# A change to a kernel

A Trainium2 kernel in raw Bass. Each change is traced through the code before it is run; then its result is given, and at the end why.

## The inputs

From the reference program:

~~~python
kernel_name = 'mk_adj_resnorm_d2_adj_r2_de5e19'
_drawn_inputs = setup_inputs
def setup_inputs(seed: int=0):
    np.random.seed(seed)
    _w = jnp.asarray
    def _rec_inputs():
        import jax
        import jax.numpy as jnp
        _gk = jax.random.key(seed)
        x = -9.806e-05 + 1 * jax.random.normal(jax.random.fold_in(_gk, 1), (2048, 64), jnp.float32)
        _a = jax.random.bernoulli(jax.random.fold_in(_gk, 2), 0.000976562, (2048, 2048))
        _af = _a.astype(jnp.float32)
        adj = _af
        return (x, adj)
    x, adj = _rec_inputs()
    def _L0_gnn_setup():
        import jax, jax.numpy as jnp
        import numpy as np
        N, D_IN, D_OUT = (4096, 64, 64)
        MAX_NEIGH = 100
        DECAY = 0.5
        key = jax.random.key(seed)
        k1, k2, k3, k4 = jax.random.split(key, 4)
        stdv = 1.0 / np.sqrt(D_OUT)
        inputs = {'input': jax.random.normal(k1, (N, D_IN), dtype=jnp.float32), 'adj': jax.random.randint(k2, (N, N), 0, 2).astype(jnp.float32), 'weight': jax.random.uniform(k3, (D_IN, D_OUT), minval=-stdv, maxval=stdv, dtype=jnp.float32), 'bias': jax.random.uniform(k4, (D_OUT,), minval=-stdv, maxval=stdv, dtype=jnp.float32)}
        return inputs
    _L0_gnn_all = _L0_gnn_setup()
    _L0_gnn_in = {k: v for k, v in _L0_gnn_all.items() if k in ('weight', 'bias')}
    del _L0_gnn_all
    def _L1_gnn_setup():
        import jax, jax.numpy as jnp
        import numpy as np
        N, D_IN, D_OUT = (8192, 64, 64)
        AVG_DEG = 32.0
        L2_EPS = 1e-12
        key = jax.random.key(seed)
        kx, ka, kw, kb = jax.random.split(key, 4)
        X = jax.random.normal(kx, (N, D_IN), dtype=jnp.float32)
        adj = (jax.random.uniform(ka, (N, N)) < AVG_DEG / N).astype(jnp.float32)
        bound = 1.0 / np.sqrt(2 * D_IN)
        W = jax.random.uniform(kw, (2 * D_IN, D_OUT), dtype=jnp.float32, minval=-bound, maxval=bound)
        b = jax.random.uniform(kb, (D_OUT,), dtype=jnp.float32, minval=-bound, maxval=bound)
        return {'X': X, 'adj': adj, 'W': W, 'b': b}
    _L1_gnn_all = _L1_gnn_setup()
    _L1_gnn_in = {k: v for k, v in _L1_gnn_all.items() if k in ('W', 'b')}
    del _L1_gnn_all
    return {'x': x, 'adj': adj, 'L0_gnn_weight': _L0_gnn_in['weight'], 'L0_gnn_bias': _L0_gnn_in['bias'], 'L1_gnn_W': _L1_gnn_in['W'], 'L1_gnn_b': _L1_gnn_in['b']}
def setup_inputs(seed=0):
    import zlib
    import numpy as np
    out = dict(_drawn_inputs(seed))
    spreads = {}
    factors = {'L1_gnn_b': 3.942}
    for name, (base, spread) in spreads.items():
        noise = np.random.default_rng([zlib.crc32(name.encode()), seed]).standard_normal(out[name].shape)
        drawn = base * np.exp(spread * noise) if base else spread * noise
        out[name] = jnp.asarray(drawn.astype(out[name].dtype))
    for name, factor in factors.items():
        out[name] = (out[name] * factor).astype(out[name].dtype)
    return out
~~~

## The kernel

This version passes the check below.

~~~python
from contextlib import ExitStack
import concourse.bass as bass
from concourse import mybir
P = 128
N, D = 2048, 64
NB = N // P
PARTS = 3
PD = PARTS * D
CH = 512
RT = CH // P
PAIRS = N // (2 * CH)
QB = 4
UNITS = 2 * NB // QB
RING = 8
WRING = 4
LAG = 3
PT = 2 * RT
SECOND = NB
FINISH = SECOND + LAG + 1
TS = 256
NEIGH = 100
EXP1 = 128
LN_EPS = 1e-5
SS_MIN = 1e-24
GENERAL_STEPS = (12, 20)
SUP_SCALE = 2.0 ** (127 - NEIGH)
BATCHES = [(0, 2), (2, 3), (3, 4)]
LAYER1 = [(0, 0), (0, 1), (1, 0), (0, 2), (0, 3), (1, 1), (2, 0), (0, 4), (1, 2), (2, 1), (0, 5), (1, 3), (2, 2),
          (1, 4), (2, 3), (1, 5), (2, 4), (2, 5)]
LAST = len(BATCHES) - 1
X1_BLOCK = NB - 4 - LAG - 1
LOOKS = {i: [] for i in range(2 * NB)}
for k in range(2 * NB):
    LOOKS[min(max(k, 4 + k // 2 if k < 8 else k), 2 * NB - 1)].append(k)
ALU = mybir.AluOpType
ACT = mybir.ActivationFunctionType
AX_X = mybir.AxisListType.X
F32 = mybir.dt.float32
BF16 = mybir.dt.bfloat16
I16 = mybir.dt.int16
I32 = mybir.dt.int32
def build(nc, x, adj, w0, b0, w1, b1, out):
    with ExitStack() as ctx:
        def sb(name, shape, dt):
            return ctx.enter_context(nc.sbuf_tensor(name, shape, dt))
        def psum(name, shape, dt):
            return ctx.enter_context(nc.psum_tensor(name, shape, dt))
        def sem(name):
            return ctx.enter_context(nc.semaphore(name))
        stage = sb("stage", [P, RING, RT, QB * P], F32)
        adjT = sb("adjT", [P, NB, N], BF16)
        wts = sb("wts", [P, 2, WRING, CH], BF16)
        xs = sb("xs", [P, NB, D], F32)
        xb = sb("xb", [P, NB, D], F32)
        xT = sb("xT", [P, NB // 2, P], F32)
        sup32 = sb("sup32", [P, NB, D], F32)
        left32 = sb("left32", [P, NB, D], F32)
        sup = sb("sup", [P, NB, PD], BF16)
        x1 = sb("x1", [P, NB, D], F32)
        x1T = sb("x1T", [P, PT // 2, P], F32)
        yu = sb("yu", [P, NB, 2, D], F32)
        ysp = sb("ysp", [P, NB, PD + 2], BF16)
        suffix = sb("suffix", [P, P], BF16)
        rest = sb("rest", [P, P], BF16)
        ident16 = sb("ident16", [P, P], BF16)
        ident32 = sb("ident32", [P, P], F32)
        wd0 = sb("wd0", [P, 2, D], F32)
        wd1 = sb("wd1", [P, 2, 2, D], F32)
        b0row = sb("b0row", [P, D], F32)
        b1row = sb("b1row", [P, D], F32)
        t0 = sb("t0", [P, 2 * PT, D], F32)
        t1 = sb("t1", [P, 2 * PT, D], F32)
        t2 = sb("t2", [P, 2 * PT, D], F32)
        var = sb("var", [P, 2, 2 * PT], F32)
        root = sb("root", [P, 2, 2 * PT], F32)
        small = sb("small", [P, 4, 2 * PT], F32)
        outs = sb("outs", [P, NB, D], F32)
        verdict = sb("verdict", [P, CH * 2], BF16)
        odd = sb("odd", [P, SECOND * 2], F32)
        odd_sum = sb("odd_sum", [P, 1], F32)
        ones = sb("ones", [P, 1], F32)
        weighted = sb("weighted", [P, 1], I32)
        def over_stage(k):
            return stage[:, k, :, :].rearrange("p r n -> p (r n)")
        g_adj, g_keep, g_decay, g_wts, g_opT, g_least = (over_stage(k) for k in (0, 1, 2, 4, 5, 6))
        g_ends = stage[:, 3, 0, 0:1]
        g_decay1 = stage[:, 2:4, :, :].rearrange("p k r n -> p (k r n)")[:, 1:N + 1]
        g_y = over_stage(7)[:, 0:NB * (D + 2)].rearrange("p (t n) -> p t n", t=NB)
        g_sup = left32
        acc = psum("acc", [P, PT, TS], F32)
        tmp = psum("tmp", [P, 2, CH], F32)
        cnt = psum("cnt", [P, 2, CH], F32)
        agg = [cnt[:, :, :].rearrange("p b (h n) -> p (b h) n", h=2), acc[:, 0:RT, :], acc[:, RT:PT, :],
               tmp[:, :, :].rearrange("p b (h n) -> p (b h) n", h=2)]
        x_loaded = [sem(f"x_loaded{h}") for h in range(2)]
        w0_loaded = sem("w0_loaded")
        par_loaded = sem("par_loaded")
        adj_loaded = [sem(f"adj_loaded{i}") for i in range(RING)]
        wd_zeroed = sem("wd_zeroed")
        zeroed = sem("zeroed")
        ident32_ready = sem("ident32_ready")
        consts = sem("consts")
        xT_done = sem("xT_done")
        xT_ready = sem("xT_ready")
        sup_done = sem("sup_done")
        sup_steps = sem("sup_steps")
        sup_left = sem("sup_left")
        xb_ready = sem("xb_ready")
        act_warm = sem("act_warm")
        resid = sem("resid")
        y_cast = sem("y_cast")
        y_left = sem("y_left")
        biased = sem("biased")
        scale_ready = sem("scale_ready")
        norm_ready = sem("norm_ready")
        dev_ready = sem("dev_ready")
        scaled = sem("scaled")
        added = sem("added")
        last_added = sem("last_added")
        squared = sem("squared")
        normed = sem("normed")
        summed = sem("summed")
        centred = sem("centred")
        spreads = sem("spreads")
        sup_ready = sem("sup_ready")
        tmp_full = sem("tmp_full")
        tmp_read = {e: sem(f"tmp_read_{e}") for e in ("dve", "act")}
        cnt_done = [sem(f"cnt_done{i}") for i in range(2)]
        w_ready = [sem(f"w_ready{i}") for i in range(2)]
        w_used = [sem(f"w_used{i}") for i in range(2)]
        acc_read = sem("acc_read")
        x1_ready = sem("x1_ready")
        y_ready = sem("y_ready")
        diag_ready = sem("diag_ready")
        agg_done = sem("agg_done")
        chain = sem("chain")
        to_root = sem("to_root")
        rooted = sem("rooted")
        out_ready = {e: sem(f"out_ready_{e}") for e in ("pool", "dve")}
        looked = sem("looked")
        odd_ready = sem("odd_ready")
        weighted_ready = sem("weighted_ready")
        g_start = sem("g_start")
        g_loaded = sem("g_loaded")
        g_operand = sem("g_operand")
        g_turned = sem("g_turned")
        g_turned_read = sem("g_turned_read")
        g_product = sem("g_product")
        g_done = sem("g_done")
        g_chain = sem("g_chain")
        g_to_root = sem("g_to_root")
        g_rooted = sem("g_rooted")
        g_x1 = sem("g_x1")
        g_y_done = sem("g_y_done")
        g_stored = sem("g_stored")
        stored = sem("stored")
        groups = [(p, NB // 2 - 1 - k, c) for p in range(PAIRS) for k in range(NB // 2) for c in range(2)]
        fills = []
        for i, g in enumerate(groups):
            if i == FINISH + 5:
                fills += [("x1T", 0)]
            if i == FINISH + 6:
                fills += [("yu", 0, 0), ("yu", 0, 1)]
            fills.append(("adj", g))
        fills += [("odd",), ("x1T", 1), ("yu", 1, 0), ("yu", 1, 1)]
        number = {f: i for i, f in enumerate(fills)}
        reader = ["act" if f in (("x1T", 0), ("yu", 0, 0), ("yu", 0, 1), ("yu", 1, 1)) else "dve" for f in fills]
        def wait_read(eng, n):
            eng.wait_ge(tmp_read[reader[n]], reader[:n + 1].count(reader[n]))
        def unit(p, bp, c):
            return p * UNITS + (NB // QB - 1 - bp // 2) * 2 + c
        def nth(p, b):
            return p * NB + NB - 1 - b
        x_v = x.rearrange("(t p) d -> p t d", p=P)
        out_v = out.rearrange("(t p) d -> p t d", p=P)
        adj_v = adj.rearrange("(c r p) (q n) -> c q p r n", r=RT, p=P, n=QB * P)
        block = ctx.enter_context(nc.Block())
        @block.sync
        def _(sp):
            for h in (1, 0):
                sp.dma_start(xs[:, h * PT:(h + 1) * PT, :], x_v[:, h * PT:(h + 1) * PT, :]).then_inc(x_loaded[h], 16)
            for p in range(PAIRS):
                for q in range(NB // QB):
                    for c in range(2):
                        u = p * UNITS + 2 * q + c
                        if u >= RING:
                            v = u - RING
                            old = (v // UNITS, 2 * (NB // QB - 1 - v % UNITS // 2), v % 2)
                            sp.wait_ge(tmp_full, number[("adj", old)] + 1)
                            sp.wait_ge(looked, groups.index(old) + 1)
                        sp.dma_start(stage[:, u % RING, :, :],
                                     adj_v[2 * p + c, NB // QB - 1 - q]).then_inc(adj_loaded[u % RING], 16)
            for g, (first, end) in enumerate(BATCHES):
                v = slice(RT * first, RT * end)
                sp.wait_ge(out_ready["pool" if g < LAST else "dve"], g + 1 if g < LAST else 1)
                sp.dma_start(out_v[:, v, :], outs[:, v, :]).then_inc(stored, 16)
            sp.wait_ge(stored, 16 * len(BATCHES))
            sp.wait_ge(weighted_ready, 1)
            with sp.If(sp.value_load(weighted[0:1, 0:1]) > 0):
                sp.wait_ge(g_start, 1)
                for layer in range(2):
                    with sp.Fori(0, NB) as t:
                        n = t + layer * NB
                        sp.wait_ge(g_done, n + 1)
                        sp.dma_start(g_adj, adj[bass.ds(t * P, P), :]).then_inc(g_loaded, 16)
                        if layer == 1:
                            sp.wait_ge(g_done, n + 2)
                            sp.dma_start(out[bass.ds(t * P, P), :], outs[:, 0, :]).then_inc(g_stored, 16)
                sp.wait_ge(g_stored, 16 * (NB + 1))
        @block.gpsimd
        def _(pool):
            nc.gpsimd.memset(ident32[:], 0.0).then_inc(zeroed, 1)
            nc.gpsimd.memset(ident16[:], 0.0).then_inc(zeroed, 1)
            nc.gpsimd.memset(suffix[:], -float(EXP1)).then_inc(zeroed, 1)
            nc.gpsimd.memset(rest[:], -float(EXP1)).then_inc(zeroed, 1)
            def select(t, op, fill, s=1):
                return nc.gpsimd.affine_select(out=t[:, :], in_=t[:, :], compare_op=op, fill=fill, base=0,
                                               pattern=[[-s, P]], channel_multiplier=s)
            pool.wait_ge(zeroed, 4)
            select(ident32, ALU.not_equal, 1.0).then_inc(ident32_ready, 1)
            select(ident16, ALU.not_equal, 1.0).then_inc(consts, 1)
            pool.wait_ge(consts, 1)
            select(suffix, ALU.is_ge, 0.0).then_inc(consts, 1)
            select(rest, ALU.is_ge, 0.0, -1).then_inc(consts, 1)
            pool.wait_ge(consts, 3)
            select(suffix, ALU.not_equal, float(EXP1 * NEIGH)).then_inc(consts, 1)
            select(rest, ALU.not_equal, -float(EXP1 * (NEIGH + 1))).then_inc(consts, 1)
            nc.gpsimd.memset(ysp[:, :, PD:PD + 2], 1.0).then_inc(consts, 1)
            pool.wait_ge(par_loaded, 16 * 6)
            for h in range(2):
                pool.wait_ge(x_loaded[h], 16)
            nc.gpsimd.tensor_tensor(xb[:, :, :], xs[:, :, :], b0row[:, :].unsqueeze(1).to_broadcast([P, NB, D]),
                                    ALU.add).then_inc(xb_ready, 1)
            for p in range(PAIRS):
                if p == 0:
                    pool.wait_ge(xb_ready, 1)
                    pool.wait_ge(acc_read, 2)
                    nc.gpsimd.tensor_tensor(t0[:, 0:PT, :], t0[:, 0:PT, :], xb[:, 0:PT, :], ALU.add).then_inc(resid, 1)
                for c in range(2):
                    pool.wait_ge(cnt_done[c], (p + 1) * NB)
                for b in range(p * PT, (p + 1) * PT):
                    d = adjT[:, b, b * P:(b + 1) * P]
                    nc.gpsimd.tensor_tensor(d, d, ident16[:, :], ALU.add).then_inc(diag_ready, 1)
                for h in range(2):
                    wait_read(pool, number[("yu", p, h)])
                u = yu[:, p * PT:(p + 1) * PT, 1, :]
                nc.gpsimd.tensor_tensor(u, u, b1row[:, :].unsqueeze(1).to_broadcast([P, PT, D]),
                                        ALU.add).then_inc(biased, 1)
                if p == 0:
                    w, y = slice(0, PT), yu[:, 0:PT, 0, :]
                    pool.wait_ge(y_cast, 1)
                    nc.gpsimd.tensor_tensor(left32[:, w, :], y, ysp[:, w, 0:D], ALU.subtract).then_inc(y_left, 1)
                    pool.wait_ge(y_cast, 2)
                    nc.gpsimd.tensor_tensor(ysp[:, w, 2 * D:3 * D], left32[:, w, :], ysp[:, w, D:2 * D],
                                            ALU.subtract).then_inc(y_ready, 1)
            pool.wait_ge(biased, PAIRS)
            for g, step in LAYER1:
                v = slice(RT * BATCHES[g][0], RT * BATCHES[g][1])
                if g == LAST:
                    continue
                w = v.stop - v.start
                if step == 0:
                    pool.wait_ge(scale_ready, g + 1)
                    nc.gpsimd.tensor_tensor(t0[:, v, :], t0[:, v, :],
                                            small[:, 3, v].unsqueeze(2).to_broadcast([P, w, D]),
                                            ALU.mult).then_inc(scaled, 1)
                    pool.wait_ge(scaled, g + 1)
                    nc.gpsimd.tensor_tensor(t0[:, v, :], t0[:, v, :], yu[:, v, 1, :], ALU.add).then_inc(added, 1)
                if step == 2:
                    pool.wait_ge(norm_ready, g + 1)
                    nc.gpsimd.tensor_tensor(t0[:, v, :], t1[:, v, :],
                                            small[:, 3, v].unsqueeze(2).to_broadcast([P, w, D]),
                                            ALU.mult).then_inc(normed, 1)
                    pool.wait_ge(normed, g + 1)
                    nc.gpsimd.tensor_tensor(t0[:, v, :], t0[:, v, :], x1[:, v, :], ALU.add).then_inc(summed, 1)
                if step == 5:
                    pool.wait_ge(dev_ready, g + 1)
                    nc.gpsimd.tensor_tensor(outs[:, v, :], t2[:, v, :],
                                            small[:, 3, v].unsqueeze(2).to_broadcast([P, w, D]),
                                            ALU.mult).then_inc(out_ready["pool"], 1)
        @block.scalar
        def _(act):
            act.wait_ge(wd_zeroed, 2)
            for h in range(2):
                act.dma_start(wd0[h * D:(h + 1) * D, h, :], w0).then_inc(w0_loaded, 16)
            nc.scalar.activation(root[0:D, 1, 0:1], wd0[0:D, 1, 0:1], ACT.Sqrt).then_inc(act_warm, 1)
            act.dma_start(b0row[:, :], b0.partition_broadcast(P)).then_inc(par_loaded, 16)
            act.dma_start(b1row[:, :], b1.partition_broadcast(P)).then_inc(par_loaded, 16)
            for h in range(2):
                act.dma_start(wd1[h * D:(h + 1) * D, h, 0, :], w1[D:2 * D, :]).then_inc(par_loaded, 16)
                act.dma_start(wd1[h * D:(h + 1) * D, h, 1, :], w1[0:D, :]).then_inc(par_loaded, 16)
            for k, h in enumerate((1, 0)):
                act.wait_ge(xT_done, k + 1)
                nc.scalar.copy(xT[:, 4 * h:4 * h + 4, :],
                               acc[:, 2 * h:2 * h + 2, :].rearrange("p a (b n) -> p (a b) n", n=P)).then_inc(xT_ready, 1)
            for k, h in enumerate((1, 0)):
                v = slice(h * PT, (h + 1) * PT)
                act.wait_ge(sup_done, k + 1)
                nc.scalar.activation(sup32[:, v, :], acc[:, 4 + 2 * h:6 + 2 * h, :].rearrange("p a (b d) -> p (a b) d", d=D),
                                     ACT.Copy, scale=SUP_SCALE).then_inc(sup_steps, 1)
                act.wait_ge(sup_steps, 3 * k + 1)
                nc.scalar.copy(sup[:, v, 0:D], sup32[:, v, :]).then_inc(sup_steps, 1)
                act.wait_ge(sup_left, k + 1)
                nc.scalar.copy(sup[:, v, D:2 * D], left32[:, v, :]).then_inc(sup_steps, 1)
            def take_root(n, k, v):
                act.wait_ge(to_root, n + 1)
                nc.scalar.activation(root[:, k, v], var[:, k, v], ACT.Sqrt).then_inc(rooted, 1)
            def act_bank(f):
                return tmp[:, number[f] % 2, :]
            def take_products(p, h):
                t = p * PT + h * RT
                act.wait_ge(tmp_full, number[("yu", p, h)] + 1)
                nc.scalar.copy(yu[:, t:t + RT, :, :],
                               act_bank(("yu", p, h)).rearrange("p (t s d) -> p t s d", t=RT, s=2))\
                    .then_inc(tmp_read["act"], 1)
            for p in range(PAIRS):
                for b in reversed(range(NB)):
                    for c in range(2):
                        n = nth(p, b)
                        act.wait_ge(cnt_done[c], n + 1)
                        if n >= WRING:
                            act.wait_ge(w_used[c], n - WRING + 1)
                        nc.scalar.activation(wts[:, c, b % WRING, :].bitcast(I16), cnt[:, c, :],
                                             ACT.Relu).then_inc(w_ready[c], 1)
                        if p == 1 and b == X1_BLOCK - 1 and c == 0:
                            take_products(0, 0)
                            take_products(0, 1)
                    if p == 1 and b == NB - 3 - LAG:
                        take_root(0, 0, slice(0, PT))
                    if p == 1 and b == X1_BLOCK:
                        act.wait_ge(tmp_full, number[("x1T", 0)] + 1)
                        nc.scalar.copy(x1T[:, :, :], act_bank(("x1T", 0)).rearrange("p (k n) -> p k n", k=4))\
                            .then_inc(tmp_read["act"], 1)
                    if p == 1 and b == X1_BLOCK - 1:
                        for h in range(2):
                            wait_read(act, number[("yu", 0, h)])
                        nc.scalar.copy(ysp[:, 0:PT, 0:D], yu[:, 0:PT, 0, :]).then_inc(y_cast, 1)
                    if p == 1 and b == X1_BLOCK - 3:
                        act.wait_ge(y_left, 1)
                        nc.scalar.copy(ysp[:, 0:PT, D:2 * D], left32[:, 0:PT, :]).then_inc(y_cast, 1)
            take_root(1, 0, slice(0, PT))
            take_products(1, 1)
            n = 2
            for g, step in LAYER1:
                v = slice(RT * BATCHES[g][0], RT * BATCHES[g][1])
                if step == 0:
                    if g < LAST:
                        act.wait_ge(added, g + 1)
                    else:
                        act.wait_ge(last_added, 1)
                    nc.scalar.activation(t1[:, v, :], t0[:, v, :], ACT.Relu).then_inc(squared, 1)
                    act.wait_ge(squared, 2 * g + 1)
                    nc.scalar.activation(t2[:, v, :], t1[:, v, :], ACT.Square).then_inc(squared, 1)
                if step == 1 or step == 4:
                    take_root(n, 1 if step == 1 else 0, v)
                    n += 1
                if step == 3:
                    act.wait_ge(centred, g + 1)
                    nc.scalar.activation(t1[:, v, :], t2[:, v, :], ACT.Square).then_inc(spreads, 1)
            act.wait_ge(weighted_ready, 1)
            with act.If(act.value_load(weighted[0:1, 0:1]) > 0):
                with act.Fori(0, 3 * NB) as n:
                    act.wait_ge(g_to_root, n + 1)
                    nc.scalar.activation(root[:, 0, 0:1], var[:, 0, 0:1], ACT.Sqrt).then_inc(g_rooted, 1)
        @block.vector
        def _(dve):
            steps = [0]
            def link(ins):
                steps[0] += 1
                ins.then_inc(chain, 1)
                dve.wait_ge(chain, steps[0])
            roots = [0]
            def tmp_bank(f):
                n = number[f]
                dve.wait_ge(tmp_full, n + 1)
                return tmp[:, n % 2, :]
            def spread(v):
                return v.unsqueeze(2).to_broadcast([P, v.shape[1], D])
            def inverse_root(k, v, ready=None):
                roots[0] += 1
                dve.wait_ge(rooted, roots[0])
                y, h = small[:, 2, v], small[:, 3, v]
                link(nc.vector.reciprocal(y, root[:, k, v]))
                link(nc.vector.tensor_tensor(h, y, y, ALU.mult))
                link(nc.vector.scalar_tensor_tensor(out=h, in0=h, scalar=-0.5, in1=var[:, k, v],
                                                    op0=ALU.mult, op1=ALU.mult))
                last = nc.vector.scalar_tensor_tensor(out=h, in0=h, scalar=1.5, in1=y, op0=ALU.add, op1=ALU.mult)
                if ready is None:
                    link(last)
                else:
                    last.then_inc(ready, 1)
                return spread(h)
            def center(v):
                link(nc.vector.reduce_sum(small[:, 0, v], t0[:, v, :], AX_X))
                link(nc.vector.scalar_tensor_tensor(out=t2[:, v, :], in0=spread(small[:, 0, v]), scalar=-1.0 / D,
                                                    in1=t0[:, v, :], op0=ALU.mult, op1=ALU.add))
            def variance(k, v):
                link(nc.vector.tensor_tensor(t1[:, v, :], t2[:, v, :], t2[:, v, :], ALU.mult))
                link(nc.vector.reduce_sum(small[:, 1, v], t1[:, v, :], AX_X))
                nc.vector.tensor_scalar(var[:, k, v], small[:, 1, v], 1.0 / D, LN_EPS,
                                        ALU.mult, ALU.add).then_inc(to_root, 1)
            def finish_layer0(p, step):
                v, w = slice(0, PT), slice(p * PT, (p + 1) * PT)
                if step == 0:
                    for c in range(2):
                        dve.wait_ge(w_used[c], (p + 1) * NB)
                        sums = acc[:, c * RT:(c + 1) * RT, 0:PD].rearrange("p t (k d) -> p t d k", k=PARTS)
                        nc.vector.reduce_sum(t0[:, c * RT:(c + 1) * RT, :], sums, AX_X).then_inc(acc_read, 1)
                if step == 1:
                    dve.wait_ge(acc_read, 2 * p + 2)
                    if p == 0:
                        dve.wait_ge(resid, 1)
                    else:
                        link(nc.vector.tensor_tensor(t0[:, v, :], t0[:, v, :], xb[:, w, :], ALU.add))
                    center(v)
                if step == 2:
                    variance(0, v)
                if step == 4:
                    r = inverse_root(0, v)
                    nc.vector.tensor_tensor(x1[:, w, :], t2[:, v, :], r, ALU.mult).then_inc(x1_ready, 1)
                if step == 5 and p == 1:
                    bank = tmp_bank(("x1T", p))
                    nc.vector.tensor_copy(x1T[:, :, :], bank.rearrange("p (k n) -> p k n", k=4)).then_inc(tmp_read["dve"], 1)
                if step == 6 and p == 1:
                    bank = tmp_bank(("yu", p, 0))
                    t = p * PT
                    nc.vector.tensor_copy(yu[:, t:t + RT, :, :],
                                          bank.rearrange("p (t s d) -> p t s d", t=RT, s=2)).then_inc(tmp_read["dve"], 1)
                    for h in range(2):
                        wait_read(dve, number[("yu", p, h)])
                if step == 7 and p == 1:
                    link(nc.vector.tensor_copy(ysp[:, w, 0:D], yu[:, w, 0, :]))
                    link(nc.vector.tensor_tensor(t0[:, v, :], yu[:, w, 0, :], ysp[:, w, 0:D], ALU.subtract))
                    link(nc.vector.tensor_copy(ysp[:, w, D:2 * D], t0[:, v, :]))
                    nc.vector.tensor_tensor(ysp[:, w, 2 * D:3 * D], t0[:, v, :], ysp[:, w, D:2 * D],
                                            ALU.subtract).then_inc(y_ready, 1)
            def look(i):
                if i > 0:
                    dve.wait_ge(looked, i)
                p, bp, c = groups[i]
                a = stage[:, unit(p, bp, c) % RING, 2 * (1 - bp % 2):2 * (1 - bp % 2) + 2, :]
                nc.vector.scalar_tensor_tensor(out=verdict[:, :].rearrange("p (r n) -> p r n", r=2), in0=a, scalar=1.0,
                                               in1=a, op0=ALU.is_equal, op1=ALU.not_equal,
                                               accum_out=odd[:, i:i + 1]).then_inc(looked, 1)
            nc.vector.memset(wd0[:], 0.0).then_inc(wd_zeroed, 1)
            nc.vector.memset(wd1[:], 0.0).then_inc(wd_zeroed, 1)
            for i, g in enumerate(groups):
                p, bp, c = g
                if i in (1, 3):
                    k = i // 2
                    v = slice((1 - k) * PT, (2 - k) * PT)
                    dve.wait_ge(sup_steps, 3 * k + 2)
                    nc.vector.tensor_tensor(left32[:, v, :], sup32[:, v, :], sup[:, v, 0:D],
                                            ALU.subtract).then_inc(sup_left, 1)
                    dve.wait_ge(sup_steps, 3 * k + 3)
                    nc.vector.tensor_tensor(sup[:, v, 2 * D:3 * D], left32[:, v, :], sup[:, v, D:2 * D],
                                            ALU.subtract).then_inc(sup_ready, 1)
                if i >= FINISH:
                    finish_layer0(0, i - FINISH)
                bank = tmp_bank(("adj", g))
                i0 = (2 * p + c) * CH
                nc.vector.tensor_scalar(adjT[:, 2 * bp:2 * bp + 2, i0:i0 + CH],
                                        bank.bitcast(BF16).rearrange("p (k n) -> p k n", k=2), 0.0, None,
                                        ALU.not_equal).then_inc(tmp_read["dve"], 1)
                for k in LOOKS[i]:
                    look(k)
            nc.vector.memset(ones[:, :], 1.0).then_inc(odd_ready, 1)
            dve.wait_ge(looked, len(groups))
            nc.vector.reduce_sum(odd_sum[:, :], odd[:, :], AX_X).then_inc(odd_ready, 1)
            finish_layer0(1, 0)
            bank = tmp_bank(("odd",))
            nc.vector.tensor_copy(weighted[0:1, :], bank[0:1, 0:1]).then_inc(tmp_read["dve"], 1)
            for step in range(1, 8):
                finish_layer0(1, step)
            wait_read(dve, number[("odd",)])
            nc.vector.sem_inc(weighted_ready, 1)
            def layer1(g, step):
                v = slice(RT * BATCHES[g][0], RT * BATCHES[g][1])
                a, b, c = t0[:, v, :], t1[:, v, :], t2[:, v, :]
                if step == 0:
                    for q in range(*BATCHES[g]):
                        u = slice(RT * q, RT * q + RT)
                        dve.wait_ge(agg_done, q + 1)
                        nc.vector.tensor_scalar(small[:, 2, u], agg[q][:, :, PD], 1.0, None,
                                                ALU.max).then_inc(chain, 1)
                        nc.vector.reduce_sum(t0[:, u, :], agg[q][:, :, 0:PD].rearrange("p t (k d) -> p t d k", k=PARTS),
                                             AX_X).then_inc(chain, 1)
                        steps[0] += 2
                    dve.wait_ge(chain, steps[0])
                    nc.vector.reciprocal(small[:, 3, v], small[:, 2, v]).then_inc(scale_ready, 1)
                    if g == LAST:
                        dve.wait_ge(scale_ready, g + 1)
                        link(nc.vector.tensor_tensor(a, a, spread(small[:, 3, v]), ALU.mult))
                        dve.wait_ge(biased, PAIRS)
                        nc.vector.tensor_tensor(a, a, yu[:, v, 1, :], ALU.add).then_inc(last_added, 1)
                if step == 1:
                    dve.wait_ge(squared, 2 * g + 2)
                    link(nc.vector.reduce_sum(small[:, 0, v], c, AX_X))
                    nc.vector.tensor_scalar(var[:, 1, v], small[:, 0, v], SS_MIN, None, ALU.max).then_inc(to_root, 1)
                if step == 2:
                    r = inverse_root(1, v, norm_ready)
                    if g == LAST:
                        dve.wait_ge(norm_ready, g + 1)
                        link(nc.vector.tensor_tensor(a, b, r, ALU.mult))
                        link(nc.vector.tensor_tensor(a, a, x1[:, v, :], ALU.add))
                if step == 3:
                    if g < LAST:
                        dve.wait_ge(summed, g + 1)
                    link(nc.vector.reduce_sum(small[:, 0, v], a, AX_X))
                    nc.vector.scalar_tensor_tensor(out=c, in0=spread(small[:, 0, v]), scalar=-1.0 / D, in1=a,
                                                   op0=ALU.mult, op1=ALU.add).then_inc(centred, 1)
                if step == 4:
                    dve.wait_ge(spreads, g + 1)
                    link(nc.vector.reduce_sum(small[:, 1, v], b, AX_X))
                    nc.vector.tensor_scalar(var[:, 0, v], small[:, 1, v], 1.0 / D, LN_EPS,
                                            ALU.mult, ALU.add).then_inc(to_root, 1)
                if step == 5:
                    dve.wait_ge(centred, g + 1)
                    r = inverse_root(0, v, dev_ready)
                    if g == LAST:
                        dve.wait_ge(dev_ready, g + 1)
                        nc.vector.tensor_tensor(outs[:, v, :], c, r, ALU.mult).then_inc(out_ready["dve"], 1)
            for g, step in LAYER1:
                layer1(g, step)
            def general(layer, t):
                n, k = t + layer * NB, [0]
                base = 1 + layer * GENERAL_STEPS[0] * NB
                def glink(ins):
                    k[0] += 1
                    ins.then_inc(g_chain, 1)
                    dve.wait_ge(g_chain, t * GENERAL_STEPS[layer] + (base + k[0]))
                def groot(m):
                    dve.wait_ge(g_rooted, m + 1)
                    y, h = small[:, 2, 0:1], small[:, 3, 0:1]
                    glink(nc.vector.reciprocal(y, root[:, 0, 0:1]))
                    glink(nc.vector.tensor_tensor(h, y, y, ALU.mult))
                    glink(nc.vector.scalar_tensor_tensor(out=h, in0=h, scalar=-0.5, in1=var[:, 0, 0:1],
                                                         op0=ALU.mult, op1=ALU.mult))
                    glink(nc.vector.scalar_tensor_tensor(out=h, in0=h, scalar=1.5, in1=y, op0=ALU.add, op1=ALU.mult))
                    return h
                def gnorm(m, dst, done):
                    glink(nc.vector.reduce_sum(small[:, 0, 0:1], a, AX_X))
                    glink(nc.vector.scalar_tensor_tensor(out=c, in0=small[:, 0, 0:1].to_broadcast([P, D]),
                                                         scalar=-1.0 / D, in1=a, op0=ALU.mult, op1=ALU.add))
                    glink(nc.vector.tensor_tensor(b, c, c, ALU.mult))
                    glink(nc.vector.reduce_sum(small[:, 1, 0:1], b, AX_X))
                    nc.vector.tensor_scalar(var[:, 0, 0:1], small[:, 1, 0:1], 1.0 / D, LN_EPS,
                                            ALU.mult, ALU.add).then_inc(g_to_root, 1)
                    r = groot(m)
                    if layer == 1:
                        dve.wait_ge(g_stored, t * 16 + 16)
                    nc.vector.tensor_scalar(dst, c, r, None, ALU.mult).then_inc(done, 1)
                a, b, c = t0[:, 0, :], t1[:, 0, :], t2[:, 0, :]
                dve.wait_ge(g_loaded, n * 16 + 16)
                if layer == 0:
                    glink(nc.vector.tensor_scalar(g_keep, g_adj, 0.0, 0.5, ALU.is_equal, ALU.max))
                    glink(nc.vector.tensor_tensor_scan(g_decay[:, ::-1], g_keep[:, ::-1], g_least, 1.0,
                                                       ALU.mult, ALU.max))
                    nc.vector.tensor_tensor(g_wts, g_decay1, g_decay, ALU.subtract).then_inc(g_operand, 1)
                else:
                    nc.vector.tensor_copy(g_wts, g_adj).then_inc(g_operand, 1)
                dve.wait_ge(g_turned, n + 1)
                nc.vector.tensor_copy(g_opT, acc[:, :, :].rearrange("p t n -> p (t n)")).then_inc(g_turned_read, 1)
                dve.wait_ge(g_product, n + 1)
                if layer == 0:
                    glink(nc.vector.tensor_tensor(a, tmp[:, 0, 0:D], xb[:, bass.ds(t, 1), :].rearrange("p t d -> p (t d)"),
                                                  ALU.add))
                    glink(nc.vector.tensor_copy(b, a))
                    gnorm(t, x1[:, bass.ds(t, 1), :].rearrange("p t d -> p (t d)"), g_done)
                else:
                    y = g_y[:, bass.ds(t, 1), 0:D].rearrange("p t d -> p (t d)")
                    u = yu[:, bass.ds(t, 1), 1, :].rearrange("p t d -> p (t d)")
                    glink(nc.vector.tensor_scalar(small[:, 2, 0:1], tmp[:, 0, D:D + 1], 1.0, 1.0, ALU.add, ALU.max))
                    glink(nc.vector.reciprocal(small[:, 3, 0:1], small[:, 2, 0:1]))
                    glink(nc.vector.tensor_tensor(a, tmp[:, 0, 0:D], y, ALU.add))
                    glink(nc.vector.scalar_tensor_tensor(out=a, in0=a, scalar=small[:, 3, 0:1], in1=u,
                                                         op0=ALU.mult, op1=ALU.add))
                    glink(nc.vector.tensor_scalar(a, a, 0.0, None, ALU.max))
                    glink(nc.vector.tensor_tensor(b, a, a, ALU.mult))
                    glink(nc.vector.reduce_sum(small[:, 0, 0:1], b, AX_X))
                    nc.vector.tensor_scalar(var[:, 0, 0:1], small[:, 0, 0:1], SS_MIN, None, ALU.max).then_inc(g_to_root, 1)
                    r = groot(t * 2 + NB)
                    glink(nc.vector.scalar_tensor_tensor(out=a, in0=a, scalar=r,
                                                         in1=x1[:, bass.ds(t, 1), :].rearrange("p t d -> p (t d)"),
                                                         op0=ALU.mult, op1=ALU.add))
                    gnorm(t * 2 + NB + 1, outs[:, 0, :], g_done)
                assert k[0] == GENERAL_STEPS[layer], k[0]
            dve.wait_ge(weighted_ready, 1)
            with dve.If(dve.value_load(weighted[0:1, 0:1]) > 0):
                dve.wait_ge(stored, 16 * len(BATCHES))
                nc.vector.sem_inc(g_stored, 16)
                nc.vector.memset(g_least, 2.0 ** -NEIGH).then_inc(g_done, 1)
                nc.vector.tensor_scalar(g_sup[:, :, :], sup32[:, :, :], 2.0 / SUP_SCALE, None, ALU.mult).then_inc(g_chain, 1)
                nc.vector.memset(g_ends, 1.0).then_inc(g_start, 1)
                dve.wait_ge(g_start, 1)
                dve.wait_ge(g_done, 1)
                dve.wait_ge(g_chain, 1)
                with dve.Fori(0, NB) as t:
                    general(0, t)
                dve.wait_ge(g_x1, 1)
                nc.vector.tensor_copy(xT[:, :, :], acc[:, 0:RT, :].rearrange("p a (b n) -> p (a b) n", n=P)).then_inc(g_x1, 1)
                dve.wait_ge(g_x1, 3)
                yv = acc[:, :, :].rearrange("p k (t s d) -> p (k t) s d", t=2, s=2)
                nc.vector.tensor_copy(g_y[:, :, 0:D], yv[:, :, 0, :]).then_inc(g_y_done, 1)
                nc.vector.memset(g_y[:, :, D:D + 2], 1.0).then_inc(g_y_done, 1)
                nc.vector.tensor_tensor(yu[:, :, 1, :], yv[:, :, 1, :],
                                        b1row[:, :].unsqueeze(1).to_broadcast([P, NB, D]), ALU.add).then_inc(g_y_done, 1)
                dve.wait_ge(g_y_done, 3)
                with dve.Fori(0, NB) as t:
                    general(1, t)
        @block.tensor
        def _(pe):
            def tmp_bank(f):
                n = number[f]
                if n >= 2:
                    wait_read(pe, n - 2)
                return tmp[:, n % 2, :]
            def transpose_adj(i):
                p, bp, c = groups[i]
                u = unit(p, bp, c)
                pe.wait_ge(adj_loaded[u % RING], 16 * (u // RING + 1))
                bank = tmp_bank(("adj", groups[i])).bitcast(BF16)
                halves = stage[:, u % RING, :, :].bitcast(BF16)
                for k in range(2):
                    for r in range(RT):
                        j0 = ((2 * bp + k) % QB) * P
                        last = nc.tensor.transpose(bank[:, k * CH + r * P:k * CH + (r + 1) * P],
                                                   halves[:, r, 2 * j0 + 1:2 * (j0 + P):2], ident16[:, :])
                last.then_inc(tmp_full, 1)
            def count(p, b, c):
                n = nth(p, b)
                i0 = (2 * p + c) * CH
                if n >= 1:
                    pe.wait_ge(w_ready[c], n)
                wait_read(pe, number[("adj", (p, b // 2, c))])
                if b < NB - 1:
                    nc.tensor.matmul(cnt[:, c, :], rest[:, :], adjT[:, b + 1, i0:i0 + CH], start=False, stop=False,
                                     skip_group_check=True)
                nc.tensor.matmul(cnt[:, c, :], suffix[:, :], adjT[:, b, i0:i0 + CH], start=(b == NB - 1), stop=True,
                                 skip_group_check=True).then_inc(cnt_done[c], 1)
            def weigh(p, b, c):
                n = nth(p, b)
                pe.wait_ge(w_ready[c], n + 1)
                if p == 0 and b in (NB - 1, PT - 1):
                    pe.wait_ge(sup_ready, 1 if b >= PT else 2)
                if b == NB - 1 and p > 0:
                    pe.wait_ge(acc_read, 2 * (p - 1) + c + 1)
                for r in range(RT):
                    last = nc.tensor.matmul(acc[:, c * RT + r, 0:PD], wts[:, c, b % WRING, r * P:(r + 1) * P],
                                            sup[:, b, :], start=(b == NB - 1 and r % 2 == 0), stop=(b == 0),
                                            skip_group_check=True)
                last.then_inc(w_used[c], 1)
            def transpose_x1(p):
                pe.wait_ge(x1_ready, p + 1)
                bank = tmp_bank(("x1T", p))
                for k in range(4):
                    t = p * PT + 2 * k
                    last = nc.tensor.transpose(bank[:, k * P:(k + 1) * P],
                                               x1[:, t:t + 2, :].rearrange("p t d -> p (t d)"), ident32[:, :])
                last.then_inc(tmp_full, 1)
            def multiply_x1(p):
                pe.wait_ge(par_loaded, 16 * 6)
                wait_read(pe, number[("x1T", p)])
                for h in range(2):
                    bank = tmp_bank(("yu", p, h))
                    for k in range(2):
                        last = nc.tensor.matmul(bank[:, k * TS:(k + 1) * TS], x1T[:, 2 * h + k, :],
                                                wd1[:, :, :, :].rearrange("p t s d -> p (t s d)"),
                                                start=True, stop=True)
                    last.then_inc(tmp_full, 1)
            def general(layer, t):
                n = t + layer * NB
                pe.wait_ge(g_operand, n + 1)
                for b in range(NB):
                    last = nc.tensor.transpose(acc[:, b // 2, (b % 2) * P:(b % 2 + 1) * P],
                                               g_wts[:, b * P:(b + 1) * P], ident32[:, :])
                last.then_inc(g_turned, 1)
                pe.wait_ge(g_turned_read, n + 1)
                for b in range(NB):
                    right, w = (g_sup, D) if layer == 0 else (g_y, D + 1)
                    last = nc.tensor.matmul(tmp[:, 0, 0:w], g_opT[:, b * P:(b + 1) * P], right[:, b, 0:w],
                                            start=(b == 0), stop=(b == NB - 1))
                last.then_inc(g_product, 1)
            def aggregate(g, half):
                for r in range(RT):
                    t = g * RT + r
                    for b in range(half * PT, half * PT + PT):
                        last = nc.tensor.matmul(agg[g][:, r, 0:PD + 1], adjT[:, b, t * P:(t + 1) * P],
                                                ysp[:, b, 0:PD + 1], start=(b == 0 and r % 2 == 0),
                                                stop=(b == NB - 1), skip_group_check=True)
                if half == 1:
                    last.then_inc(agg_done, 1)
            pe.wait_ge(ident32_ready, 1)
            for n, h in enumerate((1, 0)):
                pe.wait_ge(x_loaded[h], 16)
                for k in range(4):
                    t = h * PT + 2 * k
                    last = nc.tensor.transpose(acc[:, 2 * h + k // 2, (k % 2) * P:(k % 2 + 1) * P],
                                               xs[:, t:t + 2, :].rearrange("p t d -> p (t d)"), ident32[:, :])
                last.then_inc(xT_done, 1)
            pe.wait_ge(consts, 1)
            transpose_adj(0)
            pe.wait_ge(w0_loaded, 32)
            for n, h in enumerate((1, 0)):
                pe.wait_ge(xT_ready, n + 1)
                for k in range(4):
                    last = nc.tensor.matmul(acc[:, 4 + 2 * h + k // 2, (k % 2) * P:(k % 2 + 1) * P],
                                            xT[:, 4 * h + k, :], wd0[:, :, :].rearrange("p t d -> p (t d)"),
                                            start=True, stop=True)
                last.then_inc(sup_done, 1)
            transpose_adj(1)
            pe.wait_ge(consts, 6)
            blocks = [(p, b) for p in range(PAIRS) for b in reversed(range(NB))]
            for n, (p, b) in enumerate(blocks):
                for c in range(2):
                    count(p, b, c)
                    if n >= LAG:
                        weigh(*blocks[n - LAG], c)
                    if c == 0 and n + 2 < len(groups):
                        if n + 2 == FINISH + 5:
                            transpose_x1(0)
                        if n + 2 == FINISH + 6:
                            multiply_x1(0)
                        transpose_adj(n + 2)
            for n in range(len(blocks) - LAG, len(blocks)):
                weigh(*blocks[n], 0)
                weigh(*blocks[n], 1)
            pe.wait_ge(odd_ready, 2)
            nc.tensor.matmul(tmp_bank(("odd",))[0:1, 0:1], odd_sum[:, :], ones[:, :], start=True,
                             stop=True).then_inc(tmp_full, 1)
            pe.wait_ge(y_ready, 1)
            pe.wait_ge(diag_ready, PT)
            aggregate(0, 0)
            pe.wait_ge(acc_read, 2 * PAIRS)
            aggregate(1, 0)
            aggregate(2, 0)
            transpose_x1(1)
            multiply_x1(1)
            for n in (len(fills) - 2, len(fills) - 1):
                wait_read(pe, n)
            aggregate(3, 0)
            pe.wait_ge(y_ready, 2)
            pe.wait_ge(diag_ready, NB)
            for g in range(NB // RT):
                aggregate(g, 1)
            pe.wait_ge(weighted_ready, 1)
            with pe.If(pe.value_load(weighted[0:1, 0:1]) > 0):
                pe.wait_ge(g_start, 1)
                with pe.Fori(0, NB) as t:
                    general(0, t)
                pe.wait_ge(g_done, NB + 1)
                for k in range(NB // 2):
                    last = nc.tensor.transpose(acc[:, k // 2, (k % 2) * P:(k % 2 + 1) * P],
                                               x1[:, 2 * k:2 * k + 2, :].rearrange("p t d -> p (t d)"), ident32[:, :])
                last.then_inc(g_x1, 1)
                pe.wait_ge(g_x1, 2)
                for k in range(NB // 2):
                    last = nc.tensor.matmul(acc[:, k, :], xT[:, k, :], wd1[:, :, :, :].rearrange("p t s d -> p (t s d)"),
                                            start=True, stop=True)
                last.then_inc(g_x1, 1)
                pe.wait_ge(g_y_done, 3)
                with pe.Fori(0, NB) as t:
                    general(1, t)
_INS = ['x', 'adj', 'L0_gnn_weight', 'L0_gnn_bias', 'L1_gnn_W', 'L1_gnn_b']
_OUTS = [((N, D), 'float32')]
def kernel(**inputs):
    import numpy as _np
    import concourse.bacc as _bacc
    from concourse import mybir as _mybir
    from concourse.bass_utils import run_bass_kernel_spmd as _run
    nc = _bacc.Bacc("TRN2", target_bir_lowering=False, num_devices=1)
    arrays, args = {}, []
    for name in _INS:
        a = _np.ascontiguousarray(inputs[name])
        arrays[f"in_{name}_dram"] = a
        args.append(nc.dram_tensor(f"in_{name}_dram", a.shape, _mybir.dt.from_np(a.dtype), kind="ExternalInput").ap())
    for i, (shape, dtype) in enumerate(_OUTS):
        dt = _mybir.dt.from_np(_np.dtype(dtype))
        args.append(nc.dram_tensor(f"out_{i}_dram", shape, dt, kind="ExternalOutput").ap())
    build(nc, *args)
    r = _run(nc, [arrays], core_ids=[0])
    return r.results[0]["out_0_dram"]
~~~

## The check

Each version is built for the chip and then run in the instruction-level simulator with its race detector on. The run must end, and the outputs must be finite and agree with the reference within bounds. A version can fail by a data race, a semaphore race, a deadlock, NaN or inf, wrong values, a read of memory that it has not written, or a refusal by the build. The simulator fills memory that was never written with NaN and refuses most reads of bytes that still belong to an earlier tile. The race detector takes semaphore waits and drains, with what follows from them, as order. Queue order serves between TensorE's matmuls and transposes, except in the row-tile case below; on another engine it does not order a compute instruction's write after an earlier compute instruction's read, whatever the distance. It also counts as data races, when nothing orders them, two engines on one PSUM bank and 32-partition quadrant, reads included; two matmuls from different row tiles of one tiling mode into one bank and quadrant; and two Pool instructions in which different Q7 cores both read or both write the same 16 partitions, the cores being counted from each operand's start partition. A wait on an engine's compute instruction covers its earlier compute instructions. Most reads of SBUF or PSUM bytes last written under another tensor's name are refused, padding included.

## Change 1, to the kernel above

~~~diff
--- before.py
+++ after.py
@@ -24,9 +24,8 @@
 SS_MIN = 1e-24
 GENERAL_STEPS = (12, 20)
 SUP_SCALE = 2.0 ** (127 - NEIGH)
-BATCHES = [(0, 2), (2, 3), (3, 4)]
-LAYER1 = [(0, 0), (0, 1), (1, 0), (0, 2), (0, 3), (1, 1), (2, 0), (0, 4), (1, 2), (2, 1), (0, 5), (1, 3), (2, 2),
-          (1, 4), (2, 3), (1, 5), (2, 4), (2, 5)]
+BATCHES = [(0, 2), (2, 4)]
+LAYER1 = [(0, 0), (1, 0), (0, 1), (0, 2), (1, 1), (1, 2), (0, 3), (1, 3), (0, 4), (1, 4), (0, 5), (1, 5)]
 LAST = len(BATCHES) - 1
 X1_BLOCK = NB - 4 - LAG - 1
 LOOKS = {i: [] for i in range(2 * NB)}
~~~

### Trace

1. The diff has one hunk.
   - `BATCHES` goes from three batches to `[(0, 2), (2, 4)]`. This touches slices v of `t0`, `t1`, `t2`, `small`, `var`, `root`, `outs`, the store DMAs and `stored`.
   - `LAYER1` becomes 12 entries, and `LAST` goes from 2 to 1. This touches `scale_ready`, `added`, `last_added`, `squared`, `to_root`, `rooted`, `norm_ready`, `summed`, `centred`, `spreads`, `dev_ready` and `out_ready`.

2. Shapes: g=0 gives v = 0:8 and g=1 gives v = 8:16. `t0`, `t1`, `t2`, `small`, `var` and `root` all have 2*PT = 16 columns, and `outs` has NB = 16. Every row is covered once. `spread` takes its width from v, and Pool uses w = 8. Nothing goes out of bounds.

3. Aggregates: DVE (0,0) waits `agg_done` 1 and 2, and (1,0) waits 3 and 4. PE increments four times, in g order. Each agg[q] owns two banks: cnt, acc low, acc high, tmp. Can DVE read agg[2] while PE writes agg[3]? Yes, but those are acc and tmp banks, so there is no shared bank. The chain count grows by 2 per q, four times in all, with a wait on `steps[0]` after each pair of q.

4. Roots: DVE raises `to_root` in list order (0,1), (1,1), (0,4), (1,4), giving values 3, 4, 5, 6 after the two of layer 0. ACT's `take_root(n, ...)` starts at n=2 and meets the same four in the same order. `inverse_root` runs for (0,2), (1,2), (0,5), (1,5) and waits `rooted` 3, 4, 5, 6. Each wait therefore belongs to its own slice and its own k.

5. Could the new adjacency of (0,0) and (1,0) hang? DVE (1,0) needs agg_done 4, scale_ready 2 and biased 2. It needs nothing from ACT's g=0 work. PE's aggregates need nothing from layer 1. ACT waits `added` 1 from Pool, which needs scale_ready 1, and then `last_added` 1. Both come before DVE's (0,1), so no cycle forms.

6. `squared`: ACT makes relu g0 = 1, square g0 = 2, relu g1 = 3, square g1 = 4. The old order put a root between square g0 and relu g1; now only `last_added` stands there, and DVE raises it without waiting for square g0. Can DVE's `squared >= 2` be met by relu g1 instead of square g0? Both are ACT instructions, and the Trainium skill's PSUM page calls the ScalarE queue strict FIFO, with engine-attached updates firing on completion. The increments arrive in order, the same form as the two `xT_ready` copies. Relu g1 writes t1[8:16], disjoint from square g0's operands.

7. Slice g=0 on Pool: scaled 1, added 1; then norm_ready 1, normed 1, summed 1; then dev_ready 1.
   - DVE rewrites small[:,3,0:8] at (0,2), after rooted 3. That follows squared 2, added 1 and Pool's scale read.
   - The rewrite at (0,5) follows the `summed` wait at (0,3).
   - Meanwhile DVE works g=1 on columns 8:16 only.

8. Slice g=1 on DVE takes the LAST branches.
   - (1,0) links the multiply, waits biased 2 and adds yu[:,8:16,1,:], which Pool wrote for p=1. ACT waits `last_added`.
   - (1,2) waits norm_ready 2 (g0 raised 1), then links the multiply and the x1 add. x1[8:16] is DVE's own; `x1_ready`, PE's transpose and `tmp_full` order its write before this.
   - (1,3) skips `summed`, as both links suffice.

9. Back-to-back steps: (0,3) and (1,3) raise centred to 1 and 2. ACT waits 1 and writes t1[0:8], last read by Pool's norm before `summed`, then waits 2 and writes t1[8:16], whose DVE reader was linked. Step 4 waits spreads 1, then 2. (0,5) leaves small[:,3,0:8] for Pool under dev_ready 1; (1,5) uses other columns and waits dev_ready 2. The waits close the t2 reads too.

10. Columns 8:16 of var and root are not used by layer 0, which uses 0:8. The g=0 reuse of var[:,0,0:8] comes after the linked layer-0 reads and rooted 2.

11. Stores: SP waits out_ready pool 1 for g=0 and dve 1 for g=1. Pool and DVE each raise it once. `stored` reaches 32, which both the SP wait and the general branch expect through `len(BATCHES)`.

12. Arithmetic per element is the same expression, so values do not move. No loop count elsewhere depends on the batch number.

13. The riskiest change is the `squared` wait at (0,1) beside the unordered relu g1, and ACT's in-order increments close it. Matching root orders close the next risk. The forecast is a pass.

Verdict before the run: it passes the check (chance of passing: 93 in 100).

### Result

The version passed the check.

## Why change 1 passed

A near version failed with a data race:

~~~text
RaceCondition: Single-core race (core 0)
READ(root) without proper synchronization with prior op WRITE(root) which is Activation instruction #104, but this READ is only synchronized with Activation instructions through #103.
Prior Instruction I-483 : ACT Activation wait:S[to_root]>=8 out=[dt.float32@root_set+8:[[32, 128], [1, 4]]] in=[dt.float32@var_set+8:[[32, 128], [1, 4]], 0, 1, 0] func=ActivationFunctionType.Sqrt  update:S[rooted]++1
Current Instruction I-809 : DVE Reciprocal wait:S[rooted]>=7 out=[dt.float32@small_set+40:[[64, 128], [1, 4]]] in=[dt.float32@root_set+8:[[32, 128], [1, 4]]]  update:S[chain]++1
~~~

From that version to this one:

~~~diff
--- before.py
+++ after.py
@@ -25,7 +25,6 @@
 GENERAL_STEPS = (12, 20)
 SUP_SCALE = 2.0 ** (127 - NEIGH)
-BATCHES = [(0, 2), (2, 3), (3, 4)]
-LAYER1 = [(0, 0), (1, 0), (2, 0), (0, 1), (1, 1), (0, 2), (2, 1), (1, 2), (2, 2), (0, 3), (2, 3), (1, 3),
-          (0, 4), (2, 4), (1, 4), (0, 5), (1, 5), (2, 5)]
+BATCHES = [(0, 2), (2, 4)]
+LAYER1 = [(0, 0), (1, 0), (0, 1), (0, 2), (1, 1), (1, 2), (0, 3), (1, 3), (0, 4), (1, 4), (0, 5), (1, 5)]
 LAST = len(BATCHES) - 1
 X1_BLOCK = NB - 4 - LAG - 1
~~~

The easiest place to break is the square-root handshake. `inverse_root` does not wait by batch: it raises `roots[0]` and waits for that count. The n-th root that DVE consumes must therefore be the n-th one ACT produced. This rule comes from the code.

In this version steps 1 and 4 occur as (0,1), (1,1), (0,4), (1,4), and steps 2 and 5 as (0,2), (1,2), (0,5), (1,5). After layer 0's two roots, each consumer waits for `rooted` 3, 4, 5 and 6, which are exactly its own slice's roots.

The near version's `LAYER1` produced roots in the order (0,4), (2,4), (1,4), but consumed them as (0,5), (1,5), (2,5). Batch 1 covers columns 8:12. Its root is the eighth overall, as I-483's wait on `to_root` 8 shows. `(1,5)` makes the seventh call of `inverse_root`, so I-809 waits only for `rooted` 7 and reads `root_set+8` without order.

The two-batch grouping keeps its other counts too. `squared` becomes 2 with the square of batch 0, ahead of ACT's later instructions. Pool serves only g=0 and DVE serves g=1, the new `LAST`. SP waits for one increment from each.

On a chip. No chip run of this version is shown, and a pass in the simulator leaves that open.

The trace in hindsight. The forecast was right. Step 4 decided it: it matched the order of `to_root` with that of `inverse_root` and reached `rooted` 3, 4, 5 and 6, which recount correctly. Step 13 ranked `squared` as riskier, but the near run shows that root order is what breaks. The pass settles, for the checker, the `squared` wait questioned in step 6.

To carry over. When a schedule list is reordered or regrouped and its consumers wait on a running count, write out the producer order and the consumer order and check that each count lands on the consumer's own slice.
